# A change to a kernel

A Trainium2 kernel in raw Bass. Each change is traced through the code before it is run; then its result is given, and at the end why.

## The inputs

From the reference program:

~~~python
kernel_name = 'mk_seq_preln_d4_jaxref_r8_b746d8'
~~~

The reference program's inputs, by name, type and shape:

~~~text
L0_attn_x: float32 [8, 512, 128]
L0_attn_ln_gamma: float32 [128]
L0_attn_ln_beta: float32 [128]
L0_attn_w_qkv: float32 [128, 384]
L0_attn_b_qkv: float32 [384]
L0_attn_w_out: float32 [128, 128]
L0_attn_b_out: float32 [128]
L0_ffn_Wg: float32 [16, 128]
L0_ffn_bias_corr: float32 [16]
L0_ffn_W1: float32 [16, 64, 128]
L0_ffn_W2: float32 [16, 128, 64]
L0_ffn_Ws1: float32 [128, 128]
L0_ffn_Ws2: float32 [128, 128]
L1_attn_Wq: float32 [128, 128]
L1_attn_bq: float32 [128]
L1_attn_Wk: float32 [128, 128]
L1_attn_bk: float32 [128]
L1_attn_Wv: float32 [128, 128]
L1_attn_bv: float32 [128]
L1_attn_Wp: float32 [128, 128]
L1_attn_bp: float32 [128]
L1_ffn_Wqkv: float32 [384, 128]
L1_ffn_bqkv: float32 [384]
L1_ffn_Wo: float32 [128, 128]
L1_ffn_bo: float32 [128]
L1_ffn_g1: float32 [128]
L1_ffn_be1: float32 [128]
L1_ffn_g2: float32 [128]
L1_ffn_be2: float32 [128]
L1_ffn_Wg: float32 [8, 128]
L1_ffn_W1: float32 [8, 128, 512]
L1_ffn_b1: float32 [8, 512]
L1_ffn_W2: float32 [8, 512, 128]
L1_ffn_b2: float32 [8, 128]
L2_attn_W_in: float32 [128, 512]
L2_attn_conv_w: float32 [256, 4]
L2_attn_conv_b: float32 [256]
L2_attn_W_x: float32 [256, 33]
L2_attn_w_dt: float32 [256]
L2_attn_b_dt: float32 [256]
L2_attn_A_log: float32 [256, 16]
L2_attn_D: float32 [256]
L2_attn_W_out: float32 [256, 128]
L2_ffn_gate_w: float32 [8, 128]
L2_ffn_expert_bias: float32 [8]
L2_ffn_w_up: float32 [8, 512, 128]
L2_ffn_w_down: float32 [8, 128, 512]
L3_attn_Wq: float32 [128, 128]
L3_attn_bq: float32 [128]
L3_attn_Wk: float32 [128, 128]
L3_attn_bk: float32 [128]
L3_attn_Wv: float32 [128, 128]
L3_attn_bv: float32 [128]
L3_attn_Wo: float32 [128, 128]
L3_ffn_Wr: float32 [8, 128]
L3_ffn_A: float32 [8, 64, 128]
L3_ffn_Bw: float32 [8, 128, 64]
~~~

## The kernel

This version passes the check below. Parts that the changes do not touch are left out, as marked.

~~~python
from contextlib import ExitStack
import concourse.bass as bass
import numpy as np
from concourse import mybir
F32 = mybir.dt.float32
BF16, I32 = mybir.dt.bfloat16, mybir.dt.int32
ALU = mybir.AluOpType
ACT = mybir.ActivationFunctionType
AX = mybir.AxisListType
P = 128
B, T, C = 8, 512, 128
NT = T // P
H, HD = 16, 8
GH = 4
NG = H // GH
TERMS = [(0, 0), (1, 0), (2, 0), (0, 1), (1, 1), (0, 2)]
KT = len(TERMS) * HD
TOP_HALF = -65536
NEG = -3.0e10
# ... lines 20 to 27 stand in the diff
E8, FF, NF = 8, 512, 4
SB, SH, SD = 8, 4, 32
DI, DS, DC = 256, 16, 4
# ... lines 31 to 40 left out
PACK_C = [("win", 512), ("convw", 8), ("convb", 2), ("wxd", 256), ("wxb", 256), ("wxc", 256),
          ("wdt", 2), ("bdt", 2), ("alog", 32), ("dcol", 2), ("wout", 256), ("gw", 8), ("eb", 8),
          ("wup", 4096), ("wdn", 4096), ("wq3", 128), ("wk3", 128), ("wv3", 128), ("wo3", 128),
# ... lines 44 to 50 stand in the diff
    def __init__(self, tensor, pack):
        self.tensor, self.at, o = tensor, {}, 0
        for name, n in pack:
            self.at[name] = (o, n)
# ... lines 55 to 58 left out
class Chain:
    def __init__(self, sem):
        self.sem, self.n = sem, 0
    def __call__(self, eng, instruction):
        self.n += 1
        instruction.then_inc(self.sem, 1)
        eng.wait_ge(self.sem, self.n)
# ... lines 66 to 68 left out
        self.named, self.order = {}, {}
# ... lines 70 to 90 left out
def take_turns(programs):
    due = [[next(p), n, p] for n, p in enumerate(programs)]
    while due:
        first = min(due, key=lambda d: (d[0], d[1]))
# ... lines 95 to 100 left out
def build(nc, x, pa, pb, pc, pk, pkb, b2, sel_y, out):
    top = ExitStack()
    with top:
        def sb(ctx, name, shape, dt=F32):
            return ctx.enter_context(nc.sbuf_tensor(name, shape, dt))
# ... lines 106 to 109 left out
        kb = Pieces(sb(top, "kb", [P, width(PACK_KB)], BF16), PACK_KB)
        ident, identb = kc("ident"), kb("identb")
# ... lines 112 to 145 left out
        def run_lanes(lanes):
            with nc.Block() as block:
                @block.vector
                def _(dve):
                    take_turns(lanes("vector", dve))
                @block.gpsimd
                def _(gp):
                    take_turns(lanes("gpsimd", gp))
                @block.scalar
                def _(act):
                    take_turns(lanes("scalar", act))
                @block.sync
                def _(sp):
                    take_turns(lanes("sync", sp))
                @block.tensor
                def _(pe):
# ... lines 162 to 164 left out
        def run(streams_stages):
            with nc.Block() as block:
# ... lines 167 to 169 left out
                def _(dve):
                    take_turns(programs("vector", dve))
                @block.gpsimd
                def _(gp):
                    take_turns(programs("gpsimd", gp))
                @block.scalar
                def _(act):
                    take_turns(programs("scalar", act))
                @block.sync
                def _(sp):
                    take_turns(programs("sync", sp))
                @block.tensor
                def _(pe):
# ... lines 183 to 185 left out
        def chain_of(stages, first):
            def program(name, eng):
                start = first
                for stage, length, entry in stages:
                    yield start
                    if entry is not None and (name != "sync" or "sync" in stage):
                        eng.wait_ge(*entry)
# ... lines 193 to 214 left out
        def norm_gpsimd(st, gp, t=0.0):
# ... lines 216 to 224 left out
        def tiles(bank):
            return bank.rearrange("p (t c) -> p t c", t=NT)
        def attention(st, tag, src, wq, wk, wv, wo, bq, bk, bv, bo, scale, causal, corners, swapped,
# ... lines 228 to 230 left out
            res, base, hT, h = buf["x"], buf["base"], buf["hT"], buf["h"]
            MAXB, VALB = bank[:, 0, :], bank[:, 3, :]
            room = Room(st)
            stacked = room([P, 2, H * T // 2])
            Qs, Ks = (stacked[:, i].bitcast(BF16).rearrange("p (h t) -> p h t", h=H) for i in range(2))
# ... lines 236 to 253 left out
            def max_at(g, u):
                return M0 + g * PERIOD + u * U
# ... lines 256 to 259 left out
            def vector(dve):
# ... lines 261 to 302 left out
                for g in range(NG + 1):
                    for u in range(16):
                        if g < NG:
                            yield max_at(g, u) + 0.2
                            dve.wait_ge(S("max_scored"), 16 * g + u + 1)
# ... lines 308 to 331 left out
                dve.tensor_tensor(res[:, :, :], base[:, :, :], tiles(bank[:, 1, :]), ALU.add).then_inc(S("done"), 1)
            def gpsimd(gp):
# ... lines 334 to 345 left out
                gp.memset(stacked[:, 1], 0.0).then_inc(S("cleared"), 1)
                yield 9.0
                chain(gp, gp.memset(vaug, 0.0))
                gp.memset(vaug[:, :, :, HD:HD + 1], 1.0).then_inc(S("vaug_set"), 2)
                yield 14.0
                gp.wait_ge(*S.once("normed"))
                frm = res
                if double:
                    chain(gp, gp.tensor_tensor(base[:, :, :], res[:, :, :], src[:, :, :], ALU.add))
                    frm = base
# ... lines 356 to 361 left out
            def scalar(act):
# ... lines 363 to 367 left out
                for g in range(NG):
                    for u in range(16):
                        yield score_at(g, u) + 0.2
                        n, kt = 16 * g + u, u // GH
                        if n >= 8 and n % 4 == 0:
                            act.wait_ge(S("av_done"), n // 4 - 1)
                        act.wait_ge(S("scored"), n + 1)
                        act.activation(prob[:, kt % 2, u % GH, first_query[kt]:T], bank[:, 1 + n % 2, first_query[kt]:T],
                                       ACT.Exp, scale=scale).then_inc(S("exped"), 1)
# ... lines 377 to 380 left out
                    act.activation(oT, VALB, ACT.Copy).then_inc(S("av_taken"), 1)
            def sync(sp):
# ... lines 383 to 385 left out
                for i in range(3):
                    yield t + 10.0 + 2 * i
                    sp.wait_ge(S("parts_ready"), i + 1)
                    sp.dma_start(scratch[i].rearrange("q p t -> p q t"), parts[:, i]).then_inc(S("parts_stored"), 16)
                    yield t + 12.0 + 2 * i
                    sp.wait_ge(S("parts_stored"), 16 * (i + 1))
                    n, first = 3 - i, (0, 3, 5)[i]
                    if i == 0:
                        sp.wait_ge(S("cleared"), 1)
                    sp.dma_start(Ks[first * HD:(first + n) * HD, :, :].rearrange("p h t -> p (h t)"),
                                 of_part(scratch[i:i + 1, 1]).broadcast_to([n, HD, H * T])).then_inc(S("grouped"), 16)
                    n, first = i + 1, (5, 3, 0)[i]
                    sp.dma_start(Qs[first * HD:(first + n) * HD, :, :].rearrange("p h t -> p (h t)"),
                                 of_part(scratch[0:n, 0])).then_inc(S("grouped"), 16)
                sp.dma_start(Ks[KT:KT + 1, :, :], kb("ones", H)).then_inc(S("grouped"), 16)
                for g in range(NG):
                    yield max_at(g, 16) + 0.8
                    sp.wait_ge(S("negmax_ready"), g + 1)
                    sp.dma_start(Qs[KT:KT + 1, g * GH:(g + 1) * GH, :], negm[:, g, :]).then_inc(S("negmax_placed"), 16)
            def tensor(pe):
# ... lines 406 to 424 left out
                def max_unit(g, u):
                    n, h, j = 16 * g + u, g * GH + u // NT, u % NT
                    yield max_at(g, u)
                    if n == 0:
                        pe.wait_ge(S("grouped"), 16 * 7)
                        pe.wait_ge(S("qk_taken"), 1 if swapped else 2)
# ... lines 431 to 436 left out
                    to = max_bank(u)
                    masks = []
                    if causal:
                        masks = [(j * P, kb("causal"))]
                    if corners and j == 0:
                        masks = [(T - P, kb("cornB"))]
                    if corners and j == NT - 1:
                        masks = [(0, kb("cornA"))]
# ... lines 445 to 448 left out
                    m.then_inc(S("max_scored"), 1)
                def score_unit(g, u):
                    n, kt, head = 16 * g + u, u // GH, g * GH + u % GH
                    q0 = first_query[kt]
                    yield score_at(g, u)
                    if n % 16 == 0:
                        pe.wait_ge(S("negmax_placed"), 16 * (g + 1))
# ... lines 456 to 460 left out
                    masks = []
                    if causal:
                        masks = [(q0, kb("causalT"))]
                    if corners and kt == NT - 1:
                        masks = [(0, kb("cornA"))]
                    if corners and kt == 0:
                        masks = [(T - P, kb("cornB"))]
# ... lines 468 to 471 left out
                    i.then_inc(S("scored"), 1)
                def value_pack(a):
                    g, kt = divmod(a, NT)
# ... lines 475 to 477 left out
                    q0 = first_query[kt]
# ... lines 479 to 483 left out
                def turn_maxima(g):
                    yield max_at(g, 16)
                    pe.wait_ge(S("max_reduced"), 16 * (g + 1))
                    pe.transpose(MAXB[0:16, 0:P], mx[:, g, :], ident).then_inc(S("max_turned"), 1)
# ... lines 488 to 514 left out
                pe.wait_ge(S("o_normed"), NG)
# ... lines 516 to 523 left out
            return program, length, S.once("done")
        def rep(piece):
            return piece.unsqueeze(1).broadcast_to([P, NT, C])
        def attention_all(tag, xres, w, scale, slot, causal=False, swapped=None, double=None, bo=None,
                          load=None, store=None):
            wq, wk, wv, wo, bq, bk, bv = w
# ... lines 530 to 540 stand in the diff
                flat = banks.rearrange("p a b t -> p (a b) t")
                M, Sc, V, G = flat[:, 0:3, :], flat[:, 3:5, :], flat[:, 5:7, :], flat[:, 7, :]
                used = {}
                def S(name):
                    if name not in used:
                        used[name] = pool[len(used)]
                    return used[name]
                links = {"vector": Chain(S("vector_chain")), "gpsimd": Chain(S("gpsimd_chain"))}
                first_query = [P * kt if causal else 0 for kt in range(NT)]
                keys = [P * (j + 1) if causal else T for j in range(NT)]
                NGB = B * NG
                def at(s):
# ... lines 553 to 558 stand in the diff
                    else:
                        eng.wait_ge(S("qk_taken"), 2 * (b + 1))
                order = []
                for g in range(NGB):
                    for m in range(16):
                        order.append((g, m))
                        if g and m == 1:
                            order.append((g - 1, 16))
                order.append((NGB - 1, 16))
# ... lines 568 to 583 stand in the diff
                                              ALU.mult).then_inc(S("max_read"), 1)
                def vector_values(dve):
                    link = links["vector"]
                    for g in range(NGB):
                        b, own = divmod(g, NG)
                        yield at(16 * g + 23.5)
# ... lines 590 to 598 left out
                def vector_batch(dve, b):
# ... lines 600 to 628 left out
                    dve.tensor_tensor(vaug[:, b % 3, :, :, 0:HD],
                                      G.rearrange("p (j h d) -> p j h d", j=NT, h=H),
                                      bv.rearrange("p (h d) -> p h d", h=H).unsqueeze(1).broadcast_to([P, NT, H, HD]),
                                      ALU.add).then_inc(S("v_ready"), 1)
# ... lines 633 to 654 stand in the diff
                    veps, rstd, nmean, again = (small[:, i, :] for i in range(4))
                    yield t + 1.3
                    gp.wait_ge(S("moments"), b + 1)
# ... lines 658 to 660 left out
                    own = rstd
                    if double:
# ... lines 663 to 667 left out
                        own = again
# ... lines 669 to 671 left out
                    for j in range(NT):
                        i = gp.tensor_scalar(h[:, j, :], x[:, j, :], nmean[:, j:j + 1], own[:, j:j + 1], ALU.add, ALU.mult)
                    i.then_inc(S("h_ready"), 1)
                    if swapped:
                        yield t + 15.5
                        gp.wait_ge(S("qk_taken"), 4 * (b + 1))
                        gp.tensor_tensor(q32[:, :, :], q32[:, :, :], ro[:, :, :], ALU.add).then_inc(S("rotated"), 1)
# ... lines 679 to 694 stand in the diff
                        link(gp, i)
                        link(gp, gp.tensor_tensor(own, own, x, ALU.add))
                        i = gp.tensor_tensor(own, own, rep(bo), ALU.add)
                    elif bo is not None:
                        i = gp.tensor_tensor(own, x, rep(bo), ALU.add)
# ... lines 700 to 702 left out
                def scalar_core(act):
                    for g in range(NGB):
                        for u in range(16):
                            n, kt = 16 * g + u, u // GH
# ... lines 707 to 709 left out
                            act.wait_ge(S("scored"), n + 1)
                            act.activation(prob[:, n % 8, first_query[kt]:T], Sc[:, n % 2, first_query[kt]:T],
                                           ACT.Exp, scale=scale).then_inc(S("exped"), 1)
                def scalar_maxima(act):
                    for k, (g, m) in enumerate(order):
                        if m < 16:
                            continue
# ... lines 717 to 726 stand in the diff
                        act.wait_ge(S("av_done"), 4 * (g + 1))
                        if g:
                            act.wait_ge(S("o_turned"), g)
                        act.activation(oT[:, :], V[:, g % 2, :], ACT.Copy).then_inc(S("av_taken"), 1)
                def scalar_batch(act, b):
# ... lines 732 to 736 left out
                    if double:
                        act.activation(hT[:, :], G, ACT.Identity, bias=double[1],
                                       scale=double[0]).then_inc(S("hT_ready"), 1)
                    else:
                        act.activation(hT[:, :], G, ACT.Copy).then_inc(S("hT_ready"), 1)
                    if swapped:
# ... lines 743 to 756 stand in the diff
                            i.then_inc(S("qk_taken"), 1)
                    yield t + (21.5 if swapped else 16.0)
                    act.wait_ge(S("rest_ready"), b + 1)
                    act.activation(parts[:, 1], r32[:, :, :], ACT.Copy).then_inc(S("mid_ready"), 1)
                    yield at(64 * b + 75)
# ... lines 762 to 764 left out
                    act.activation(hT2[:, :], V[:, 1, :], ACT.Copy).then_inc(S("oT_ready"), 1)
                def sync_set(sp):
                    yield 0.0
# ... lines 768 to 797 stand in the diff
                        sp.dma_start(store[:, b, :, :], xres[:, b, :, :]).then_inc(S("x_stored"), 16)
# ... lines 799 to 837 stand in the diff
                        pe.wait_ge(S("exped"), 4 * (a + 1))
                        if kt == 0:
                            if g % NG == 0:
                                pe.wait_ge(S("v_ready"), b + 1)
                            if g >= 2:
                                pe.wait_ge(S("o_normed"), g - 1)
                            if g % NG == 1 and b:
                                pe.wait_ge(S("done"), b)
                        q0 = first_query[kt]
                        for hl in range(GH):
                            i = pe.matmul(V[32 * hl:32 * hl + 32, g % 2, q0:T], vaug[:, b % 3, kt, g % NG * GH + hl, :],
                                          prob[:, (4 * a + hl) % 8, q0:T], start=kt == 0, stop=kt == NT - 1,
                                          skip_group_check=True)
                        i.then_inc(S("av_done"), 1)
# ... lines 852 to 862 stand in the diff
                            values(a)
                def tensor_values(pe):
                    for g in range(NGB):
                        yield at(16 * g + 22)
# ... lines 867 to 870 left out
                def tensor_batch(pe, b):
# ... lines 872 to 874 left out
                    if b:
                        pe.wait_ge(S("qk_taken"), (4 if swapped else 2) * b)
# ... lines 877 to 902 left out
                    turn(pe, onorm[:, :, :], V[:, 1, :]).then_inc(S("o_back"), 1)
                    yield at(64 * b + 77)
                    pe.wait_ge(S("oT_ready"), b + 1)
                    for j in range(NT):
# ... lines 907 to 913 stand in the diff
                def all_lanes(name, eng):
                    return [lane(eng) for lane in lanes[name]] + [batches[name](eng, b) for b in range(B)]
                run_lanes(all_lanes)
# ... lines 917 to 919 left out
        def rank(st, dve, big, vals, n, ranks, t=NT):
            link = st.chain["vector"]
            shape = [P, t, n, n]
            other, own = vals.unsqueeze(2).broadcast_to(shape), vals.unsqueeze(3).broadcast_to(shape)
# ... lines 924 to 931 left out
        def load_constants(block):
            @block.sync
            def _(sp):
# ... lines 935 to 938 left out
            def _(dve):
# ... lines 940 to 942 left out
            def _(gp):
# ... lines 944 to 947 left out
        def load_weights(pairs):
            def body(block):
                @block.sync
                def _(sp):
# ... lines 952 to 958 left out
        def load_x(st, views):
            def sync(sp):
                yield 0.0
                for own, v in views:
                    sp.dma_start(own, v).then_inc(st.sem("x_loaded"), 16)
            return {"sync": sync}, 3.0, (st.sem("x_loaded"), 16 * len(views))
        def store_x(st, views):
            def sync(sp):
                yield 0.0
                for own, v in views:
                    sp.dma_start(v, own).then_inc(st.sem("x_stored"), 16)
# ... lines 970 to 996 left out
        def moe0(st, wa, tag):
# ... lines 998 to 1006 left out
            def vector(dve):
# ... lines 1008 to 1020 left out
                hi, lo = (gsc[:, i].rearrange("p t g q -> p (t g) q") for i in range(2))
# ... lines 1022 to 1063 left out
                dve.tensor_tensor(x_sb[:, :, :], x_sb[:, :, :], tiles(bank[:, 3, :]), ALU.add).then_inc(S("done"), 1)
# ... lines 1065 to 1070 left out
            def scalar(act):
                yield 7.0
                act.wait_ge(S("logits"), 1)
                act.activation(elog, bank[:, 3, 0:NT * E0].rearrange("p (t e) -> p t e", t=NT), ACT.Exp,
                               scale=-1.0).then_inc(S("exp_logits"), 1)
# ... lines 1076 to 1124 left out
            xres = sb(ctx, "xres", [P, B, NT, C])
# ... lines 1126 to 1348 left out
                dve.tensor_tensor(x_sb[:, :, :], h_sb[:, :, :], base[:, :, :], ALU.add).then_inc(S("done"), 1)
# ... lines 1350 to 1393 left out
        def mamba(st, wc, acoef, sel_sum):
# ... lines 1395 to 1404 left out
            G = room([96, 2, 8, T], BF16)
# ... lines 1406 to 1478 left out
                dve.tensor_tensor(x_sb[:, :, :], x_sb[:, :, :], tiles(bank[:, 0, :]), ALU.add).then_inc(S("done"), 1)
# ... lines 1480 to 1527 left out
            def sync(sp):
                scratch = dt_dram[st.index]
                for i in range(3):
# ... lines 1531 to 1540 left out
                    sp.dma_start(G[32 * i:32 * i + 32, :, :, :].rearrange("l q b t -> l (q b) t"),
                                 scratch[i].rearrange("q (b l) t -> l (q b) t", l=32)).then_inc(S("grouped"), 16)
            def tensor(pe):
# ... lines 1544 to 1560 left out
                pe.wait_ge(S("grouped"), 48)
# ... lines 1562 to 1593 left out
        def moe2(st, wc):
            buf, link = st.buf, st.chain["vector"]
            bank = banks[:, st.index]
            x_sb, y_sb, h_sb, hT, base = buf["x"], buf["y"], buf["h"], buf["hT"], buf["base"]
# ... lines 1598 to 1600 left out
            parts = experts(st, S, 12.0, 7.4, ACT.Gelu, wc("wup"), wc("wdn"), None, lg[:, 5], acc, hbuf, "centred")
# ... lines 1602 to 1613 left out
            def vector(dve):
# ... lines 1615 to 1644 left out
                dve.tensor_tensor(x_sb[:, :, :], h_sb[:, :, :], base[:, :, :], ALU.add).then_inc(S("done"), 1)
# ... lines 1646 to 1650 left out
            def gpsimd(gp):
# ... lines 1652 to 1654 left out
                gp.tensor_tensor(base[:, :, :], x_sb[:, :, :], y_sb[:, :, :], ALU.add).then_inc(S("base_ready"), 1)
# ... lines 1656 to 1658 left out
        def lora3(st, wc):
            buf, link = st.buf, st.chain["vector"]
            bank = banks[:, st.index]
            x_sb, y_sb, hT, base = buf["x"], buf["y"], buf["hT"], buf["base"]
# ... lines 1663 to 1665 left out
            def vector(dve):
# ... lines 1667 to 1671 left out
                dve.tensor_copy(cls, hT[:, 0:1].broadcast_to([P, P])).then_inc(S("hT_ready"), 1)
# ... lines 1673 to 1685 left out
                pair = gt[:, 5].rearrange("p (c two) -> p c two", two=2)
                dve.tensor_copy(gt[0:64, 7, 0:4], pair[0:64, :, 0])
                dve.tensor_copy(gt[64:128, 7, 0:4], pair[64:128, :, 1]).then_inc(S("gates_ready"), 1)
# ... lines 1689 to 1691 left out
                dve.tensor_tensor(x_sb[:, :, :], base[:, :, :], tiles(bank[:, 2, :]), ALU.add).then_inc(S("done"), 1)
            def gpsimd(gp):
# ... lines 1694 to 1696 left out
                gp.tensor_tensor(base[:, :, :], x_sb[:, :, :], y_sb[:, :, :], ALU.add).then_inc(S("base_ready"), 1)
            def scalar(act):
# ... lines 1699 to 1701 left out
                for c in range(4):
# ... lines 1703 to 1706 left out
                    act.activation(mid[:, c, :], bank[:, c % 2, :], ACT.Copy, scale=gt[:, 7, c:c + 1]).then_inc(S("mid_ready"), 1)
# ... lines 1708 to 1728 left out
        with ExitStack() as ctx:
# ... lines 1730 to 1735 left out
            def decay_rates(block):
                @block.scalar
                def _(act):
                    act.activation(acoef[:, :], wc("alog"), ACT.Exp).then_inc(load_sem, 1)
                @block.vector
                def _(dve):
# ... lines 1742 to 1746 left out
            def plan_c(st, n):
                own, b = st.buf["x"][:, :, :], bass.ds(n, 1)
# ... lines 1749 to 1752 left out
                yield attention(st, "a3_", st.buf["y"], wc("wq3"), wc("wk3"), wc("wv3"), wc("wo3"),
                                c3[:, 0:1], c3[:, 1:2], wc("bv3"), None, float(HD) ** -0.5, False, True,
                                None, None, False)
# ... lines 1756 to 1761 stand in the diff
    sel16 = np.zeros((P, 8, P), np.float32)
    for e in range(E0):
        sel16[[e, e + E0, e + 2 * E0], e // 2, (e % 2) * 64:(e % 2 + 1) * 64] = 1
    sel_y = np.zeros((P, 4, 32), np.float32)
# ... lines 1766 to 1770 left out
    causal = np.where(p[None, :] > p[:, None], NEG, 0.0)
    corner_a, corner_b = np.zeros((P, P)), np.zeros((P, P))
    corner_a[P - 1, 0] = NEG
    corner_b[0, P - 1] = NEG
    same = np.where(p[None, :] % 16 == p[:, None] % 16, 0.0, NEG)
    sel_g = np.zeros((P, 4, P))
    for part in range(3):
        for j in range(4):
# ... lines 1779 to 1785 stand in the diff
    cos = np.cos(angle)[rows // 2].astype(np.float32)
    sin = (np.sin(angle)[rows // 2] * np.where(rows % 2 == 0, -1.0, 1.0)[:, None]).astype(np.float32)
    return np.concatenate([ident, tri16], 1), kb, sel_y.reshape(P, P), cos, sin
def kernel(**inputs):
# ... lines 1790 to 1792 left out
    def row(v):
        return np.broadcast_to(v.reshape(1, -1), (P, v.size))
    def packed(pieces, pack):
        for (name, n) in pack:
            assert pieces[name].shape == (P, n), (name, pieces[name].shape)
        return np.ascontiguousarray(np.concatenate([pieces[name] for name, _ in pack], 1))
# ... lines 1799 to 1819 stand in the diff
        "wq": wqkv[0:128].T, "wk": wqkv[128:256].T, "wv": wqkv[256:384].T, "wo": a["L1_ffn_Wo"].T,
        "cols": np.stack([bqkv[0:128], bqkv[128:256]], 1), "bv": row(bqkv[256:384]), "bo": row(a["L1_ffn_bo"]),
        "g1": row(a["L1_ffn_g1"]), "be1": row(a["L1_ffn_be1"]), "g2": row(a["L1_ffn_g2"]),
        "be2": row(a["L1_ffn_be2"]), "wg": a["L1_ffn_Wg"].T,
        "b1": a["L1_ffn_b1"].reshape(32, 128).T,
# ... lines 1825 to 1855 left out
~~~

## The check

Each version is built for the chip and then run in the instruction-level simulator with its race detector on. The run must end, and the outputs must be finite and agree with the reference within bounds. A version can fail by a data race, a semaphore race, a deadlock, NaN or inf, wrong values, a read of memory that it has not written, or a refusal by the build. The simulator fills memory that was never written with NaN and refuses most reads of bytes that still belong to an earlier tile. The race detector takes semaphore waits and drains, with what follows from them, as order. Queue order serves between TensorE's matmuls and transposes, except in the row-tile case below; on another engine it does not order a compute instruction's write after an earlier compute instruction's read, whatever the distance. It also counts as data races, when nothing orders them, two engines on one PSUM bank and 32-partition quadrant, reads included; two matmuls from different row tiles of one tiling mode into one bank and quadrant; and two Pool instructions in which different Q7 cores both read or both write the same 16 partitions, the cores being counted from each operand's start partition. A wait on an engine's compute instruction covers its earlier compute instructions. Most reads of SBUF or PSUM bytes last written under another tensor's name are refused, padding included.

## Change 1, to the kernel above

~~~diff
--- before.py
+++ after.py
@@ -20,8 +20,9 @@
 EPS = 1e-5
 OFFSET_A, OFFSET_C = 11.0, 11.0
 DEPTH = 28
-LEAD_IN = 92
-LAST = P - 1
+LEAD_IN = 110
+HALF = P // 2
+LAST = HALF - 1
 LOG1P = [0.999999969882, -0.499994931336, 0.33319096488, -0.248429790329, 0.191059928245,
          -0.13663213965, 0.0782255570325, -0.0295049865433, 0.00523262925133]
 E0, I0 = 16, 64
@@ -44,7 +45,9 @@
           ("cols3", 2), ("bv3", 128), ("wr3", 8), ("a3", 512), ("b3", 512)]
 PACK_K = [("ident", 128), ("tri16", 256)]
 PACK_KB = [("identb", 128), ("causal", 128), ("causalT", 128), ("cornA", 128), ("cornB", 128),
-           ("block", 512), ("selG", 512), ("ones", 512), ("sel16", 1024)]
+           ("block", 512), ("selG", 512), ("ones", 512), ("sel16", 1024),
+           ("maxL0", 128), ("maxL1", 128), ("scoreL0", 128), ("scoreL1", 128),
+           ("maxR0", 64), ("maxR1", 64), ("scoreR0", 64), ("scoreR1", 64)]
 def width(pack):
     return sum(n for _, n in pack)
 class Pieces:
@@ -530,11 +533,11 @@
             with ExitStack() as ctx:
                 def room(name, shape, dt=F32):
                     return sb(ctx, tag + name, shape, dt)
-                Qs, Ks = room("Qs", [P, 2, H, T], BF16), room("Ks", [P, 2, H, T], BF16)
+                Qs, Ks = room("Qs", [P, 4, H // 2, T], BF16), room("Ks", [P, 4, H // 2, T], BF16)
                 vaug, prob = room("vaug", [P, 3, NT, H, 32]), room("prob", [P, 8, T])
                 q32, r32, ro = room("q32", [P, 2, T]), room("r32", [P, 2, T]), room("ro", [P, 2, T])
                 parts = room("parts", [P, 3, 2, T], BF16)
-                h, base = room("h", [P, NT, C]), room("base", [P, 2, NT, C])
+                h, base = room("h", [P, NT, C]), room("base", [P, 3, NT, C])
                 hT, hT2, oT, onorm = room("hT", [P, T]), room("hT2", [P, T]), room("oT", [P, T]), room("onorm", [P, NT, C])
                 stats, mom, small = room("stats", [P, NT, 6]), room("mom", [P, NT, 2]), room("small", [P, 8, NT])
                 mx, negm, rden = room("mx", [P, 2, 16]), room("negm", [16, 2, P], BF16), room("rden", [P, 2, NT, GH])
@@ -553,6 +556,11 @@
                     return 60.0 + s * slot
                 def begin(b):
                     return at(64 * b - LEAD_IN)
+                def wait_grouped(eng, batches):
+                    for n in range(4):
+                        eng.wait_ge(S("grouped_%d" % n), 96 * batches)
+                def tri_table(name, lo):
+                    return kb(name)[lo:lo + HALF, :]
                 def wait_high(eng, b):
                     if swapped:
                         eng.wait_ge(S("high_ready"), b + 1)
@@ -568,16 +576,17 @@
                 def max_at(g, m):
                     return at(16 * (g + 1) + 1 - DEPTH) + 0.1 if m == 16 else at(16 * g + m - DEPTH)
                 def max_of(g, m):
-                    return 4 * (g % NG) + m // NT, m % NT
+                    par, pair, j = (m + 1) % 2, m // 8, m // 2 % NT
+                    return par, 2 * (g % NG) + pair, j, par * 8 + pair * NT + j
                 def vector_core(dve):
                     for k, (g, m) in enumerate(order):
                         yield max_at(g, m) + 0.35
                         if m == 16 and g >= 2:
-                            dve.wait_ge(S("negmax_placed"), 16 * (g - 1))
+                            dve.wait_ge(S("negmax_placed"), 32 * (g - 1))
                         dve.wait_ge(S("max_scored"), k + 1)
                         if m < 16:
-                            j = m % NT
-                            dve.tensor_reduce(mx[:, g % 2, m:m + 1], M[:, k % 3, 0:keys[j]], AX.X,
+                            _, _, j, col = max_of(g, m)
+                            dve.tensor_reduce(mx[:, g % 2, col:col + 1], M[:, k % 3, 0:keys[j]], AX.X,
                                               ALU.max).then_inc(S("max_read"), 1)
                         else:
                             dve.tensor_scalar(negm[:, g % 2, :], M[0:16, k % 3, 0:P], -1.0, None,
@@ -633,22 +642,18 @@
                     yield at(64 * b + 79.5)
                     dve.wait_ge(S("base_ready"), b + 1)
                     dve.wait_ge(S("out_projected"), b + 1)
-                    dve.tensor_tensor(xres[:, b, :, :], base[:, b % 2, :, :], tiles(V[:, 1, :]),
+                    dve.tensor_tensor(xres[:, b, :, :], base[:, b % 3, :, :], tiles(V[:, 1, :]),
                                       ALU.add).then_inc(S("done"), 1)
-                def scalar_set(act):
-                    yield 0.0
-                    act.activation(Ks[:, 0, :, :], kb("ones").unsqueeze(1).broadcast_to([P, H, T]),
-                                   ACT.Copy, scale=0.0).then_inc(S("Ks_cleared_0"), 1)
                 def vector_set(dve):
-                    yield begin(0) + 0.5
-                    dve.memset(Qs[:, 0, :, :], 0.0).then_inc(S("Qs_cleared_0"), 1)
+                    for n in range(4):
+                        yield begin(0) + (0.5 if n < 2 else 21.0)
+                        dve.memset(Qs[:, n, :, :], 0.0).then_inc(S("cleared"), 1)
+                        dve.memset(Ks[:, n, :, :], 1.0).then_inc(S("cleared"), 1)
                 def gpsimd_set(gp):
                     for n in range(3):
                         yield begin(0) + (6.0 if n == 0 else 25.0)
                         links["gpsimd"](gp, gp.memset(vaug[:, n, :, :, :], 0.0))
                         gp.memset(vaug[:, n, :, :, HD:HD + 1], 1.0).then_inc(S("vaug_set"), 1)
-                    gp.memset(Qs[:, 1, :, :], 0.0).then_inc(S("Qs_cleared_1"), 1)
-                    gp.memset(Ks[:, 1, :, :], 0.0).then_inc(S("Ks_cleared_1"), 1)
                 def gpsimd_batch(gp, b):
                     t, link = begin(b), links["gpsimd"]
                     x = xres[:, b]
@@ -679,16 +684,16 @@
                     yield t + (19.0 if swapped else 13.5)
                     wait_high(gp, b)
                     if b:
-                        gp.wait_ge(S("grouped"), 192 * b)
+                        wait_grouped(gp, b)
                     gp.tensor_tensor(r32[:, :, :], q32[:, :, :], parts[:, 0], ALU.subtract).then_inc(S("rest_ready"), 1)
                     yield t + (22.5 if swapped else 17.0)
                     gp.wait_ge(S("rest_ready"), b + 1)
                     gp.wait_ge(S("mid_ready"), b + 1)
                     gp.tensor_tensor(parts[:, 2], r32[:, :, :], parts[:, 1], ALU.subtract).then_inc(S("low_ready"), 1)
                     yield t + (25.0 if swapped else 19.5)
-                    if b >= 2:
-                        gp.wait_ge(S("done"), b - 1)
-                    own = base[:, b % 2]
+                    if b >= 3:
+                        gp.wait_ge(S("done"), b - 2)
+                    own = base[:, b % 3]
                     if double:
                         for j in range(NT):
                             i = gp.tensor_scalar(own[:, j, :], x[:, j, :], nmean[:, j:j + 1], rstd[:, j:j + 1], ALU.add, ALU.mult)
@@ -717,10 +722,12 @@
                         yield max_at(g, m) + 1.6
                         act.wait_ge(S("max_read"), k + 1)
                         if g:
-                            act.wait_ge(S("negmax_placed"), 16 * g)
-                        own = GH * (g % NG)
-                        act.dma_start(Qs[LAST:P, g // NG % 2, own:own + GH, :],
-                                      negm[:, g % 2, :]).then_inc(S("negmax_placed"), 16)
+                            act.wait_ge(S("negmax_placed"), 32 * g)
+                        own = 2 * (g % NG)
+                        for par in range(2):
+                            at_row = HALF * par + LAST
+                            act.dma_start(Qs[at_row:at_row + 1, g // NG % 4, own:own + 2, :],
+                                          negm[8 * par:8 * par + 8, g % 2, :]).then_inc(S("negmax_placed"), 16)
                 def scalar_values(act):
                     for g in range(NGB):
                         yield at(16 * g + 20.5)
@@ -743,14 +750,14 @@
                         yield t + 18.0
                         act.wait_ge(S("rotated"), b + 1)
                         if b:
-                            act.wait_ge(S("grouped"), 192 * b)
+                            wait_grouped(act, b)
                         act.activation(parts[:, 0], q32[:, :, :], ACT.Copy).then_inc(S("high_ready"), 1)
                     else:
                         for n, bias in enumerate((bq, bk)):
                             yield t + 10.5 + 2.0 * n
                             act.wait_ge(S("qk_projected"), 2 * b + n + 1)
                             if n == 0 and b:
-                                act.wait_ge(S("grouped"), 192 * b)
+                                wait_grouped(act, b)
                                 act.wait_ge(S("rest_ready"), b)
                             act.activation(q32[:, n, :], G, ACT.Identity, bias=bias)
                             i = act.activation(parts[:, 0, n, :], G, ACT.Identity, bias=bias)
@@ -768,30 +775,32 @@
                     if load is not None:
                         for b in range(B):
                             sp.dma_start(xres[:, b, :, :], load[:, b, :, :]).then_inc(S("x_loaded_%d" % b), 16)
-                    for n in range(2):
-                        sp.wait_ge(S("Ks_cleared_%d" % n), 1)
-                        sp.dma_start(Ks[LAST:P, n, :, :], kb("ones", H)).then_inc(S("ones_set"), 16)
-                    sp.wait_ge(S("ones_set"), 32)
                 def sync_batch(sp, b):
-                    t = begin(b)
+                    t, sent = begin(b), 0
                     for i in range(3):
-                        yield max(t + (19.0 + 3.0 * i if swapped else 13.6 + 3.6 * i), at(64 * b - 63 + 2 * i))
+                        yield t + (19.0 + 4.0 * i if swapped else 13.6 + 4.0 * i)
                         if i == 0:
                             wait_high(sp, b)
-                            sp.wait_ge(S("Ks_cleared_%d" % (b % 2)), 1)
-                            sp.wait_ge(S("Qs_cleared_%d" % (b % 2)), 1)
+                            sp.wait_ge(S("cleared"), 2 * min(b + 1, 4))
                             if b:
-                                sp.wait_ge(S("grouped"), 192 * b)
-                            if b >= 2:
-                                sp.wait_ge(S("scored"), 64 * (b - 1))
+                                wait_grouped(sp, b)
+                            if b >= 4:
+                                sp.wait_ge(S("scored"), 64 * (b - 3))
                         else:
                             sp.wait_ge(S(("mid_ready", "low_ready")[i - 1]), b + 1)
                         for term, (q_part, k_part) in enumerate(TERMS):
-                            at_term = slice(term * HD, (term + 1) * HD)
-                            if k_part == i:
-                                sp.dma_start(Ks[at_term, b % 2, :, :], parts[:, i, 1, :]).then_inc(S("grouped"), 16)
-                            if q_part == i:
-                                sp.dma_start(Qs[at_term, b % 2, :, :], parts[:, i, 0, :]).then_inc(S("grouped"), 16)
+                            for stacked, own, n in ((Ks, k_part, 1), (Qs, q_part, 0)):
+                                if own != i:
+                                    continue
+                                yield t + (19.0 + 4.0 * i if swapped else 13.6 + 4.0 * i) + 0.1 * sent
+                                for par in range(2):
+                                    to, frm = HALF * par + term * HD, HALF * par
+                                    sent += 1
+                                    if sent > 4:
+                                        sp.wait_ge(S("grouped_%d" % (sent % 4)), 96 * b + 16 * ((sent - 1) // 4))
+                                    sp.dma_start(stacked[to:to + HD, b % 4, :, :],
+                                                 parts[frm:frm + HALF, i, n, :]
+                                                 ).then_inc(S("grouped_%d" % (sent % 4)), 16)
                     if store is not None:
                         yield at(64 * b + 81)
                         sp.wait_ge(S("done"), b + 1)
@@ -799,39 +808,51 @@
                         if b == B - 1:
                             sp.wait_ge(S("x_stored"), 16 * B)
                 def tensor_core(pe):
+                    def turn_maxima(k):
+                        g, _ = order[k]
+                        pe.wait_ge(S("max_read"), k if g == NGB - 1 else k - 2)
+                        pe.transpose(M[0:16, k % 3, 0:P], mx[:, g % 2, :], ident).then_inc(S("max_scored"), 1)
                     def maxima(k):
                         g, m = order[k]
                         b = g // NG
+                        if g % NG == 0 and m == 0:
+                            wait_grouped(pe, b + 1)
                         if k >= 3:
                             pe.wait_ge(S("max_read"), k - 2)
-                        if m == 16:
-                            pe.wait_ge(S("max_read"), k if g == NGB - 1 else k - 2)
-                            pe.transpose(M[0:16, k % 3, 0:P], mx[:, g % 2, :], ident).then_inc(S("max_scored"), 1)
-                            return
-                        if g % NG == 0 and m == 0:
-                            pe.wait_ge(S("grouped"), 192 * (b + 1))
-                            pe.wait_ge(S("ones_set"), 32)
-                        head, j = max_of(g, m)
-                        masks = [(j * P, kb("causal"))] if causal else []
-                        i = pe.matmul(M[:, k % 3, 0:keys[j]], Qs[0:LAST, b % 2, head, j * P:(j + 1) * P],
-                                      Ks[0:LAST, b % 2, head, 0:keys[j]], start=True, stop=not masks)
-                        for c, mask in masks:
-                            i = pe.matmul(M[:, k % 3, c:c + P], identb, mask, start=False, stop=True)
-                        i.then_inc(S("max_scored"), 1)
+                        par, pair, j, _ = max_of(g, m)
+                        lo = HALF * par
+                        i = pe.matmul(M[:, k % 3, 0:keys[j]], Qs[lo:lo + LAST, b % 4, pair, j * P:(j + 1) * P],
+                                      Ks[lo:lo + LAST, b % 4, pair, 0:keys[j]], start=True, stop=not causal)
+                        if not causal:
+                            i.then_inc(S("max_scored"), 1)
+                    def mask_maxima(k):
+                        g, m = order[k]
+                        par, _, j, _ = max_of(g, m)
+                        lo, q = HALF * par, j * P
+                        pe.matmul(M[:, k % 3, q:q + HALF], tri_table("maxL0", lo), tri_table("maxR0", lo),
+                                  start=False, stop=False)
+                        pe.matmul(M[:, k % 3, q + HALF:q + P], tri_table("maxL1", lo), tri_table("maxR1", lo),
+                                  start=False, stop=True).then_inc(S("max_scored"), 1)
                     def score(n):
                         g, u = divmod(n, 16)
-                        b, kt, head = g // NG, u // GH, 4 * (g % NG) + u % GH
+                        b, kt, hl = g // NG, u // GH, u % GH
                         if u == 0:
-                            pe.wait_ge(S("negmax_placed"), 16 * (g + 1))
+                            pe.wait_ge(S("negmax_placed"), 32 * (g + 1))
                         if n >= 2:
                             pe.wait_ge(S("exped"), n - 1)
+                        lo, pair = HALF * (hl % 2), 2 * (g % NG) + hl // 2
                         q0 = first_query[kt]
-                        masks = [(q0, kb("causalT"))] if causal else []
-                        i = pe.matmul(Sc[:, n % 2, q0:T], Ks[:, b % 2, head, kt * P:(kt + 1) * P],
-                                      Qs[:, b % 2, head, q0:T], start=True, stop=not masks)
-                        for c, mask in masks:
-                            i = pe.matmul(Sc[:, n % 2, c:c + P], identb, mask, start=False, stop=True)
-                        i.then_inc(S("scored"), 1)
+                        i = pe.matmul(Sc[:, n % 2, q0:T], Ks[lo:lo + HALF, b % 4, pair, kt * P:(kt + 1) * P],
+                                      Qs[lo:lo + HALF, b % 4, pair, q0:T], start=True, stop=not causal)
+                        if not causal:
+                            i.then_inc(S("scored"), 1)
+                    def mask_score(n):
+                        u = n % 16
+                        lo, q0 = HALF * (u % 2), first_query[u // GH]
+                        pe.matmul(Sc[:, n % 2, q0:q0 + HALF], tri_table("scoreL0", lo), tri_table("scoreR0", lo),
+                                  start=False, stop=False)
+                        pe.matmul(Sc[:, n % 2, q0 + HALF:q0 + P], tri_table("scoreL1", lo), tri_table("scoreR1", lo),
+                                  start=False, stop=True).then_inc(S("scored"), 1)
                     def values(a):
                         g, kt = divmod(a, NT)
                         b = g // NG
@@ -852,11 +873,19 @@
                     k = 0
                     for s in range(-DEPTH, 64 * B + 8):
                         yield at(s)
-                        while k < len(order) and max_at(*order[k]) < at(s + 1) - 0.01:
+                        first = k
+                        if k < len(order) and order[k][1] < 16 and max_at(*order[k]) < at(s + 1) - 0.01:
                             maxima(k)
                             k += 1
                         if 0 <= s < 64 * B:
                             score(s)
+                        if causal and k > first:
+                            mask_maxima(first)
+                        if causal and 0 <= s < 64 * B:
+                            mask_score(s)
+                        if k < len(order) and order[k][1] == 16 and max_at(*order[k]) < at(s + 1) - 0.01:
+                            turn_maxima(k)
+                            k += 1
                         a, r = divmod(s - 5, 4)
                         if 0 <= a < 16 * B and r == 0:
                             yield at(s) + 0.1
@@ -907,7 +936,7 @@
                         i = pe.matmul(V[:, 1, j * P:(j + 1) * P], hT2[:, j * P:(j + 1) * P], wo, start=True, stop=True)
                     i.then_inc(S("out_projected"), 1)
                 lanes = {"vector": [vector_set, vector_core, vector_values], "gpsimd": [gpsimd_set],
-                         "scalar": [scalar_set, scalar_core, scalar_maxima, scalar_values], "sync": [sync_set],
+                         "scalar": [scalar_core, scalar_maxima, scalar_values], "sync": [sync_set],
                          "tensor": [tensor_core, tensor_values]}
                 batches = {"vector": vector_batch, "gpsimd": gpsimd_batch, "scalar": scalar_batch,
                            "sync": sync_batch, "tensor": tensor_batch}
@@ -1756,6 +1785,22 @@
                 yield lora3(st, wc)
                 yield store_x(st, [(own, out_b[:, b, :, :])])
             together(plan_c, B // 2, OFFSET_C)
+def triangles():
+    n = P // 2
+    r = np.arange(n)
+    later = np.where(r[None, :] > r[:, None], NEG, 0.0)
+    left = {name: np.zeros((n, P)) for name in ("maxL0", "maxL1", "scoreL0", "scoreL1")}
+    right = {"maxR0": later.copy(), "maxR1": later.copy(), "scoreR0": later.T.copy(), "scoreR1": later.T.copy()}
+    left["maxL0"][r, r] = 1
+    left["maxL1"][r[:-1], n + r[:-1]] = 1
+    left["maxL1"][n - 1, :n] = 1
+    right["maxR1"][n - 1] = NEG
+    left["scoreL0"][r[1:], r[1:]] = 1
+    left["scoreL0"][0, n:] = 1
+    right["scoreR0"][0] = NEG
+    left["scoreL1"][r, n + r] = 1
+    table = np.concatenate([*left.values(), *right.values()], 1)
+    return np.concatenate([table, table], 0)
 def fixed_tables():
     ident = np.eye(P, dtype=np.float32)
     tri16 = np.tile((np.arange(16)[None, :] < np.arange(16)[:, None]).astype(np.float32).reshape(1, 256), (P, 1))
@@ -1779,7 +1824,7 @@
             for l in range(GD):
                 sel_g[part * 32 + j * GD + l, j, l::GD] = 1
     kb = np.concatenate([ident, causal, causal.T, corner_a, corner_b, np.tile(same, (1, 4)),
-                         sel_g.reshape(P, -1), np.ones((P, 512)), sel16.reshape(P, -1)], 1).astype(np.float32)
+                         sel_g.reshape(P, -1), np.ones((P, 512)), sel16.reshape(P, -1), triangles()], 1).astype(np.float32)
     theta = np.power(np.float32(10000.0), (2.0 * np.arange(HD // 2) / HD).astype(np.float32)).astype(np.float32)
     angle = (np.arange(T, dtype=np.float32)[None, :] * theta[:, None]).astype(np.float32).astype(np.float64)
     rows = np.arange(P) % HD
@@ -1799,21 +1844,22 @@
     tables, tables_b, sel_y, cos, sin = fixed_tables()
     wqkv0, bqkv0 = a["L0_attn_w_qkv"], a["L0_attn_b_qkv"]
     order = np.arange(P).reshape(H, HD).T.reshape(-1)
-    swap = order ^ 1
+    pairs = np.arange(P).reshape(H // 2, 2, HD).transpose(1, 2, 0).reshape(-1)
+    swap = pairs ^ 1
     pa = {
-        "wq0": wqkv0[:, 0:128][:, order], "wk0": wqkv0[:, 128:256][:, order], "wv0": wqkv0[:, 256:384], "wo0": a["L0_attn_w_out"],
+        "wq0": wqkv0[:, 0:128][:, pairs], "wk0": wqkv0[:, 128:256][:, pairs], "wv0": wqkv0[:, 256:384], "wo0": a["L0_attn_w_out"],
         "bv0": row(bqkv0[256:384]), "bo0": row(a["L0_attn_b_out"]),
-        "cols0": np.stack([a["L0_attn_ln_gamma"], a["L0_attn_ln_beta"], bqkv0[0:128][order],
-                           bqkv0[128:256][order]], 1),
+        "cols0": np.stack([a["L0_attn_ln_gamma"], a["L0_attn_ln_beta"], bqkv0[0:128][pairs],
+                           bqkv0[128:256][pairs]], 1),
         "wg0": a["L0_ffn_Wg"].T, "bc0": row(a["L0_ffn_bias_corr"]),
         "w1_0": a["L0_ffn_W1"].reshape(1024, 128).T, "ws1_0": a["L0_ffn_Ws1"].T,
         "w2_0": a["L0_ffn_W2"].transpose(0, 2, 1).reshape(8, 128, 128).transpose(1, 0, 2).reshape(128, 1024),
         "ws2_0": a["L0_ffn_Ws2"].T,
-        "wq1": a["L1_attn_Wq"][order].T, "wk1": a["L1_attn_Wk"][order].T, "wv1": a["L1_attn_Wv"].T, "wp1": a["L1_attn_Wp"].T,
+        "wq1": a["L1_attn_Wq"][pairs].T, "wk1": a["L1_attn_Wk"][pairs].T, "wv1": a["L1_attn_Wv"].T, "wp1": a["L1_attn_Wp"].T,
         "wqs1": a["L1_attn_Wq"][swap].T, "wks1": a["L1_attn_Wk"][swap].T,
         "bv1": row(a["L1_attn_bv"]), "bp1": row(a["L1_attn_bp"]),
-        "cols1": np.stack([a["L1_attn_bq"][order], a["L1_attn_bk"][order], a["L1_attn_bq"][swap], a["L1_attn_bk"][swap]], 1),
-        "cos1": cos[order], "sin1": sin[order],
+        "cols1": np.stack([a["L1_attn_bq"][pairs], a["L1_attn_bk"][pairs], a["L1_attn_bq"][swap], a["L1_attn_bk"][swap]], 1),
+        "cos1": cos[pairs], "sin1": sin[pairs],
     }
     wqkv, bqkv = a["L1_ffn_Wqkv"], a["L1_ffn_bqkv"]
     pb = {
~~~

### Trace

1. Hunks in order.
- Constants: `LEAD_IN` 110, `HALF` 64, `LAST` 63.
- `PACK_KB`: eight new bf16 tables, 768 columns.
- `Qs`, `Ks` become `[P, 4, 8, T]`; `base` gets 3 slots.
- Helpers `wait_grouped` (`grouped_0..3` at 96 a batch) and `tri_table`.
- `max_of` returns parity, pair, j, column; `vector_core` waits `negmax_placed` in 32s.
- `vector_batch` reads `base[:, b % 3]`; `scalar_set` goes; `vector_set` clears four slots on `cleared`; the Pool memsets of slot 1 go.
- `gpsimd_batch`, `scalar_batch`: `wait_grouped`, `done >= b - 2`.
- `scalar_maxima`: two DMAs into rows 63 and 127.
- `sync_set` loses the ones row; `sync_batch` issues 24 DMAs a batch over four semaphores.
- `tensor_core`: 63- and 64-row matmuls at partition 0 or 64 into `M` and `Sc`; masks moved into separate functions; `turn_maxima` split off.
- Host: `triangles()`, `pairs` ordering.

2. Space and semaphores. `Qs` is 4·8·512·2 = 32768 bytes, as 2·16·512·2 was. Growth is 2048 bytes for `base` and 1536 for `kb`; the total cannot be formed. Six semaphore names go (`grouped`, `ones_set`, four `*_cleared_*`) and five come, so `pool` is asked for one fewer.

3. The `grouped_n` counts. `TERMS` gives 6 K and 6 Q placements, two DMAs each, so `sent` runs 1..24 and each semaphore gets 6·16 = 96 a batch, matching `96 * batches`. Are two DMAs in flight on one semaphore? `sent` = 5 waits `grouped_1 >= 96b + 16`, which is DMA 1 complete; `sent` = 8 waits `grouped_0 >= 96b + 16·(7//4)`, DMA 4; `sent` = 24 waits `96b + 80`, five earlier ones. `sent` 1..4 follow `wait_grouped(sp, b)`. One DMA is in flight per semaphore and every waited value has one meaning. Batch b's first yield, `begin(b) + 13.6`, is 64 slots after batch b−1's, whose last yield is about 2.2 + 21.6 (27 swapped) after its begin; the slot length is left out.

4. `cleared`. DVE increments 8 times, Qs then Ks per slot. Batch 0 waits 2, batch 1 waits 4, batch 3 and later wait 8: both memsets of slot `b % 4` are covered. The memsets carry no wait of their own. Rows 48..62 and 112..126 hold Q = 0, K = 1 and add zero; rows 63 and 127 of `Ks` hold the ones that `ones_set` used to guard. PE reads them after `wait_grouped(pe, b + 1)`, which follows SP's `cleared` wait through the DMAs.

5. Slot reuse. SP overwrites slot `b % 4` after `scored >= 64(b − 3)`: for b = 4 that is 64, all scores of batch 0, and a wait on a PE instruction covers the earlier maxima matmuls. Row 63 for batch 4 is written after `max_read`, which follows PE's `wait_grouped(pe, 5)` and so the same `scored` wait. `base`: b = 3 waits `done >= 1`, the read of slot 0 by batch 0; b = 7 waits 5, batch 4, slot 1. These are right.

6. `negmax_placed`. Each group adds 32 through two DMAs; all waits are multiples of 32, and ACT waits `32 * g` before issuing the next pair, so 32(g+1) means both landed. The maxima matmuls read `lo:lo + 63` and never row 63 or 127, so they do not meet these DMAs.

7. Layout. `pairs[par·64 + d·8 + pair] = (2·pair + par)·8 + d`. The DMA takes 64 partitions × 512 into 8 partitions × 8 × 512: row d, pair, t in the same order. Score: hl = 1, g = 1 gives lo 64, pair 2, head 5 = `g % NG * GH + hl`. Column `par·8 + pair·4 + j` becomes a `negm` row; rows `8·par..` land as (pair, j·128 + p), 1024 elements on both sides. m = 0..15 covers each (par, pair, j) once.

8. Masks. `maxL0ᵀ·maxR0` gives NEG for key > query among the first 64. `maxL1` row 63 with `maxR1[63] = NEG` masks keys 64..127 for queries 0..63; query 127 needs no mask, so the borrowed row costs nothing. `scoreL0` row 0 masks keys 64..127 for queries 0..63, and key 0 needs none; `scoreL1` handles the lower corner. Each mask uses the same `lo` as its main matmul and `start=False` onto columns that matmul wrote. The interleaved `start=True` of `score` is in another bank.

9. Increment order. With DEPTH 28, step s issues `maxima` of unit s + 28, then its mask; `turn_maxima` for g falls at `16(g+1) + 1 − 28 + 0.1`, the step of (g+1, 1), after that unit's mask. `max_scored` therefore counts in k order. Its wait `max_read >= k − 2` covers entry k − 3, which is (g, 15); the last group waits k. One `maxima` a step keeps pace with the units.

10. Row tiles on `Sc`. Bank `n % 2` and `lo = 64·(hl % 2)` share parity, so each score bank only ever sees one row tile. No conflict there.

11. Row tiles on `M`. Bank `k % 3` sees both tiles. The Trainium skill (PSUM — Partial Sum Buffer) states that different row tiles may not write one bank at once and software must synchronise them. Is entry k ordered after entry k − 3? `pe.wait_ge(S("max_read"), k - 2)` waits on DVE's read of entry k − 3, which waited `max_scored >= k − 2`, the last matmul into that bank. For k = 3 (par 0, bank 0) this follows k = 0 (par 1, bank 0) by that chain; for k ≥ 3 the wait is unconditional. The transpose into `M[0:16]` has the same wait, and the next writer of its bank waits for DVE's read of it. Every change of tile on a bank has a semaphore between.

12. Operand legality. `Qs[64:127]` and `Ks[64:127]` both start at 64, a tile position the Trainium skill (TensorE: Matmul & The Clock Gate) lists as allowed when it matches the operands' start. Both mask operands start at `lo`, bf16 against bf16, into fp32 PSUM within one bank. The source `negm[8:16]` is a DMA operand, with partitions from dim 0. The Trainium skill does not say whether passing from 64-row to 128-row matmuls (`values`, into `V`) needs a wait; those go to other banks.

13. Removed waits. `ones_set` and the per-slot clears are replaced by `cleared` (step 4). The WAR on `parts` keeps its guard through `wait_grouped` on Pool and ACT. The earlier `begin(b)` moves batch work 18 slots ahead; the printed waits there name only earlier batches (`scored >= 64(b − 3)`, `done >= b − 2`), and `vaug[:, b % 3]`, written after `begin(b)` at 64b − 110, follows batch b − 3, whose `values` finish near 64b − 127. The wait guarding that write is left out.

14. Weighing. No printed line leads to a race, a stuck wait or a wrong value. The riskiest new access is the alternation of row tiles 0 and 64 on the `M` banks, closed by `pe.wait_ge(S("max_read"), k - 2)`. What remains open is the `vaug` guard, the slot timing and the SBUF total, all in unprinted lines. The forecast is a pass.

Verdict before the run: it passes the check (chance of passing: 62 in 100).

### Result

The version passed the check. It also gave the right result on a Trainium2 chip.

## Why change 1 passed

A near version failed with a semaphore race:

~~~text
SemaphoreRace: SP (I-3330) waits for semaphore $132 signal_31 >= 16, which can be met by SP (I-3325) (incremented it to 16) and also by SP (I-3328) (incremented it to 64): on hardware the wait may pass after either.
~~~

From that version to this one (the hunks that bear on the fault; 4 others are left out):

~~~diff
--- before.py
+++ after.py
@@ -557,4 +557,7 @@
                 def begin(b):
                     return at(64 * b - LEAD_IN)
+                def wait_grouped(eng, batches):
+                    for n in range(4):
+                        eng.wait_ge(S("grouped_%d" % n), 96 * batches)
                 def tri_table(name, lo):
                     return kb(name)[lo:lo + HALF, :]
@@ -781,5 +784,5 @@
                             sp.wait_ge(S("cleared"), 2 * min(b + 1, 4))
                             if b:
-                                sp.wait_ge(S("grouped"), 384 * b)
+                                wait_grouped(sp, b)
                             if b >= 4:
                                 sp.wait_ge(S("scored"), 64 * (b - 3))
@@ -795,7 +798,8 @@
                                     sent += 1
                                     if sent > 4:
-                                        sp.wait_ge(S("grouped"), 384 * b + 16 * (sent - 4))
+                                        sp.wait_ge(S("grouped_%d" % (sent % 4)), 96 * b + 16 * ((sent - 1) // 4))
                                     sp.dma_start(stacked[to:to + HD, b % 4, :, :],
-                                                 parts[frm:frm + HALF, i, n, :]).then_inc(S("grouped"), 16)
+                                                 parts[frm:frm + HALF, i, n, :]
+                                                 ).then_inc(S("grouped_%d" % (sent % 4)), 16)
                     if store is not None:
                         yield at(64 * b + 81)
~~~

The change doubles the placement DMAs to 24 a batch and throttles them to four in flight, which needs waits on partial counts. The rule comes from the Trainium skill (DMA: Bandwidth & Descriptors): when DMAs in flight share a semaphore, a partial count can be filled by a later DMA, so each in-flight slot needs its own semaphore.

The near version kept one `grouped`. At b = 0, `sent` = 5 it ran `sp.wait_ge(S("grouped"), 384 * b + 16 * (sent - 4))`, a wait for 16 with four DMAs outstanding, totalling 64. The message fits: I-3330 waits for 16, met by I-3325 (to 16) or I-3328 (to 64), likely the first and fourth placement DMAs.

The passing version increments `grouped_%d` by `sent % 4` and waits `96 * b + 16 * ((sent - 1) // 4)`. For `sent` = 5 that is 16 on `grouped_1`, which only DMA 1 has raised; for `sent` = 24 it is 80 on `grouped_0`, after DMAs 4, 8, 12, 16 and 20. The first four DMAs of a later batch follow `wait_grouped(sp, b)`. Each semaphore thus has one DMA in flight, and 96 a batch is its full total of six. Whether the near version gives wrong values on a chip is not run.

The trace in hindsight. Step 3 decided it: one DMA in flight per `grouped_n`, the lines the near version lacked.

Step 2's semaphore count holds. Six is right for names removed (`grouped`, `ones_set`, `Ks_cleared_0`, `Ks_cleared_1`, `Qs_cleared_0`, `Qs_cleared_1`), and five come, so `pool` is asked for one fewer. Two phrases are too wide. Step 3's "last yield" is the last placement yield; with `store` set, `sync_batch` yields once more at `at(64 * b + 81)`. Step 13's "name only earlier batches" holds for the slot-reuse waits; waits such as `S("mid_ready"), b + 1` name the batch itself. Neither changes its step's conclusion.

Steps 2, 3 and 13 rested on left-out lines: the SBUF total, the slot length and the `vaug` guard. The pass settles the space, the lane timing and that guard for the checker, and the chip run gave the right result with mixed 64-row and 128-row matmuls (step 12).

To carry over. When a change throttles DMAs by waiting on a partial count, check that each increment a wait does not count is ordered after that wait or after the increments it counts; several DMAs in flight on one semaphore without such an order allow a wait only on their full total.
